# A change to a kernel

A Trainium2 kernel in raw Bass. Each change is traced through the code before it is run; then its result is given, and at the end why.

## The inputs

From the reference program:

~~~python
kernel_name = 'mk_gnn_resnorm_d4_gnn_r32_f0b73e'
~~~

The reference program's inputs, by name, type and shape:

~~~text
x: float32 [3125, 128]
src: int32 [100000]
dst: int32 [100000]
edge_attr_32: float32 [100000, 32]
edge_type_9: int32 [100000]
edge_weight: float32 [100000]
L0_gnn_W1: float32 [128, 128]
L0_gnn_b1: float32 [128]
L0_gnn_W2: float32 [128, 128]
L0_gnn_b2: float32 [128]
L1_gnn_Wq: float32 [128, 128]
L1_gnn_bq: float32 [128]
L1_gnn_Wk: float32 [128, 128]
L1_gnn_bk: float32 [128]
L1_gnn_Wv: float32 [128, 128]
L1_gnn_bv: float32 [128]
L1_gnn_We: float32 [32, 128]
L1_gnn_Wskip: float32 [128, 128]
L1_gnn_bskip: float32 [128]
L1_gnn_W1: float32 [128, 128]
L1_gnn_b1: float32 [128]
L1_gnn_W2: float32 [128, 128]
L1_gnn_b2: float32 [128]
L3_gnn_weights: float32 [3, 18, 128, 128]
L3_gnn_biases: float32 [3, 18, 128]
~~~

## The kernel

This version passes the check below. Parts that the changes do not touch are left out, as marked.

~~~python
from contextlib import ExitStack
import numpy as np
import concourse.bass as bass
from concourse import mybir
ALU = mybir.AluOpType
ACT = mybir.ActivationFunctionType
F32 = mybir.dt.float32
I32 = mybir.dt.int32
U16 = mybir.dt.uint16
BF16 = mybir.dt.bfloat16
AX = mybir.AxisListType
P = 128
D = 128
N = 3125
E = 100000
BLOCKS = -(-N // P)
ROWS = BLOCKS * P
TILES = -(-E // P)
EDGES = TILES * P
PAD_NODE = ROWS - 1
CHUNK = 5
# ... lines 22 to 24 left out
GROUP = 8
SLOTS = 64
RING = SLOTS // GROUP
ROUNDS = -(-PAIRS // (2 * GROUP))
PAIRS_PAD = ROUNDS * 2 * GROUP
PAIR_BLOCKS = -(-PAIRS_PAD // P)
PAIR_COLS = PAIR_BLOCKS * P
HEADS = 4
# ... lines 33 to 35 left out
RELATIONS = 9
RW = 2 * RELATIONS * D
HW = RELATIONS * D
PIECE = 3 * D
PIECES = HW // PIECE
REC = 4
NODES = 5
WINDOWS = ROWS // NODES
CHUNK_W = 4
REGIONS = 4
# ... lines 46 to 48 left out
W_WAYS = 4
W_GROUPS = -(-(TILES + WINDOWS - 1) // GROUP)
W_PAIRS = W_GROUPS * GROUP
W_BLOCKS = -(-W_PAIRS // P)
W_COLS = W_BLOCKS * P
SPLIT_BLOCKS = -(-SPLITS // P)
SCAT = 17
SCAT_ROUNDS = TILES // (2 * SCAT)
BIG = 1.0e30
# ... lines 58 to 63 stand in the diff
    spent = []
    def __init__(self, nc, stack):
        self.nc, self.stack = nc, stack
    @classmethod
    def clear(cls, nc):
# ... lines 69 to 71 left out
    def sb(self, name, shape, dt=F32):
        return self.stack.enter_context(self.nc.sbuf_tensor(name, shape, dt))
    def sem(self, name):
        s = self.nc.alloc_semaphore(name)
        Memory.spent.append(s)
        return s
class Chain:
    def __init__(self, eng, sem, start=0):
        self.eng, self.sem, self.start, self.n = eng, sem, start, 0
    def __call__(self, ins):
        self.n += 1
        ins.then_inc(self.sem, 1)
        self.eng.wait_ge(self.sem, self.start + self.n)
def pairs_of(ps, half, width):
    return [ps[:, (half * GROUP // 2 + j // 2) * BANK + (j % 2) * (BANK // 2):][:, 0:width] for j in range(GROUP)]
def load_and_record(nc, S, dram, w):
    with ExitStack() as stack:
        m = Memory(nc, stack)
        raw = {k: m.sb("raw_" + k, [P, TILES], I32) for k in ("src", "dst", "next", "type")}
# ... lines 91 to 95 left out
        filled, loaded, placed = m.sem("filled"), m.sem("loaded"), m.sem("placed")
        consts, packed, counted, summed, flagged = (m.sem(n) for n in (
# ... lines 98 to 100 left out
        listed, located = m.sem("listed"), m.sem("located")
        full = E // TILES
        rest = E - full * TILES
        even = full - full % 16
# ... lines 105 to 108 left out
        def _(pool):
# ... lines 110 to 113 left out
            pool.affine_select(out=S["ident"][:, :], in_=S["ident"][:, :], compare_op=ALU.is_equal, fill=0.0,
                               base=0, pattern=[[-1, P]], channel_multiplier=1).then_inc(placed, 1)
            pool.affine_select(out=S["strict"][:, :], in_=S["strict"][:, :], compare_op=ALU.is_gt, fill=0.0,
                               base=0, pattern=[[1, P]], channel_multiplier=-1).then_inc(placed, 1)
            pool.iota(S["col"][:, :], pattern=[[1, P]], base=0, channel_multiplier=0,
                      allow_small_or_imprecise_dtypes=True).then_inc(placed, 1)
            pool.iota(S["part"][:, :], pattern=[[0, 1]], base=0, channel_multiplier=1,
                      allow_small_or_imprecise_dtypes=True).then_inc(placed, 1)
            pool.wait_ge(placed, 4)
        def edge_list(eng, tile, a, start, done):
# ... lines 124 to 126 left out
            eng.dma_start(tile[full:full + 1, 0:rest - start], a[start + full * TILES:E].rearrange("(p c) -> p c", p=1)).then_inc(done, 16)
# ... lines 128 to 189 left out
            link(dve.tensor_tensor(falls[:, :], raw["dst"][:, :], raw["next"][:, :], ALU.is_gt))
# ... lines 191 to 207 left out
def sort_by_key(nc, S, name, field, keys, shift):
    with ExitStack() as stack:
# ... lines 210 to 215 left out
        at = m.sb(name + "_at", [P, TILES])
# ... lines 217 to 219 left out
        first = m.sb(name + "_first", [P, 1])
        ranked, prefixed, order, again = (m.sem(name + n) for n in ("_ranked", "_prefixed", "_order", "_again"))
        rv = S["rec"][:, :].rearrange("p (c r) -> p c r", r=REC)
        STEPS = 5
# ... lines 224 to 257 left out
def scatter_records(nc, S, name, target, attr_from=None, attr_to=None):
    with ExitStack() as stack:
        m = Memory(nc, stack)
        place = m.sb(name + "_place", [P, 2 * SCAT], I32)
        carry = m.sb(name + "_carry", [P, 2 * SCAT * REC])
        feats = m.sb(name + "_feats", [P, 2 * SCAT * EDGE_DIM]) if attr_from is not None else None
        copied = [m.sem(f"{name}_copied{h}") for h in range(2)]
        sent = [m.sem(f"{name}_sent{h}") for h in range(2)]
        fetched = [m.sem(f"{name}_fetched{h}") for h in range(2)]
        aside = m.sem(name + "_aside")
# ... lines 268 to 324 left out
RECORD_PARTS = {"index": 6, "link": 302, "l0": 70, "m0": 30, "project": 22, "maxima": 82, "weigh": 100, "m1": 42, "l2": 76, "norm": 0}
RECORD_PARTS["norm"] = TILES - sum(RECORD_PARTS.values())
def part_of(stage):
    names = list(RECORD_PARTS)
    first = sum(RECORD_PARTS[n] for n in names[:names.index(stage)])
    return first, first + RECORD_PARTS[stage]
class Stair:
    def __init__(self, m, S, name, per, pair_blocks, outputs, stored=False):
        self.name, self.per, self.blocks, self.outputs, self.stored = name, per, pair_blocks, outputs, stored
# ... lines 334 to 336 left out
        self.rows = m.sb(name + "_rows", [P, pair_blocks, P * REC])
# ... lines 338 to 344 left out
        self.count = m.sb(name + "_count", [P, pair_blocks + SPLIT_BLOCKS])
# ... lines 346 to 354 left out
        self.turned_columns = m.sb(name + "_rowsteps", [self.steps_of, P], I32)
def index_stage(nc, S, dram, tag, node_field, records, specs, send=None):
    with ExitStack() as stack:
# ... lines 358 to 360 left out
        wide = m.sb(tag + "_wide", [P, 2, widest])
        below = m.sb(tag + "_below", [P, TILES])
        ready, spread, tiled, stepped, flipped, listed = (m.sem(tag + n) for n in (
            "_iota", "_spread", "_tiled", "_stepped", "_flipped", "_listed"))
        got = [m.sem(f"{tag}_got{k}") for k in range(len(stairs))]
        order, built, turned, kept, filed, saved = (m.sem(tag + n) for n in (
# ... lines 367 to 411 left out
        def _(dve):
            link = Chain(dve, order)
            def climb_of(s, k):
# ... lines 415 to 430 left out
                steps, held_i, count = s.columns, s.held_i, s.count
# ... lines 432 to 513 left out
def sort_by_block(nc, S, dram):
    DIGITS = ((0, 12, 4096.0), (32, 6, 64.0), (64, 0, 1.0))
    ROWS3 = 96
    PIECES = [(lo, min(lo + BANK, TILES)) for lo in range(0, TILES, BANK)]
    with ExitStack() as stack:
# ... lines 519 to 529 left out
        first = m.sb("sb_first", [ROWS3, 1])
        before = m.sb("sb_before", [ROWS3, 1])
        base_i = m.sb("sb_basei", [ROWS3, TILES], I32)
        digits = m.sb("sb_digits", [ROWS3, TILES], BF16)
        place = m.sb("sb_place", [P, TILES])
# ... lines 535 to 625 left out
def send_records(pool, S, dram, stage):
    first, last = part_of(stage)
# ... lines 628 to 630 left out
def link_nodes(nc, S, dram):
    WHOLE, REST = divmod(W_GROUPS, W_WAYS)
    MAIN = KEYS // 16 * 16
    with ExitStack() as stack:
# ... lines 635 to 643 left out
        evicted, saved = ([m.sem(f"ln_{n}{r}") for r in range(REGIONS)] for n in ("evicted", "saved"))
# ... lines 645 to 647 left out
        def _(pool):
            tiles = dram["attr"].rearrange("(t e) d -> t (e d)", e=P)
            first, last = part_of("link")
# ... lines 651 to 683 left out
        def _(pe):
            pe.wait_ge(blank, 2)
            pe.sem_inc(paired, W_WAYS)
            def group(i, q):
                start = i * (W_WAYS * GROUP) + q * GROUP
                _, slots = nc.values_load_multi_w_load_instructions(
                    steps[0:1, bass.ds(start, GROUP)], engines=[mybir.EngineType.PE], min_val=0,
                    max_val=(CHUNK_W * REGIONS - 1) * 2 * P, skip_runtime_bounds_check_because="window numbers modulo the windows held")
# ... lines 692 to 704 left out
        def _(act):
# ... lines 706 to 709 left out
            with act.Fori(0, SPLITS // REGIONS) as i:
                for r in range(REGIONS):
                    ends = act.value_load(steps[0:1, bass.ds(i * REGIONS + (r + 2 * W_COLS), 1)], min_val=W_WAYS + 1,
                                          max_val=W_PAIRS // GROUP + W_WAYS)
# ... lines 714 to 720 left out
        def _(sp):
            with sp.Fori(0, SPLITS // REGIONS) as i:
                for r in range(REGIONS):
                    sp.wait_ge(evicted[r], i + 1)
                    for lo, hi in ((0, MAIN), (MAIN, KEYS)):
                        for k in range(2):
                            sp.dma_start(dram["linked"][k, bass.ds(i * (REGIONS * CHUNK_W) + r * CHUNK_W, CHUNK_W), lo:hi, :].rearrange("w k s -> k w s"),
                                         out[lo:hi, r, :].rearrange("k (w a s) -> k w a s", a=2, s=P)[:, :, k, :]).then_inc(saved[r], 16)
            for r in range(REGIONS):
                sp.wait_ge(saved[r], 64 * (SPLITS // REGIONS + 1))
def linked_sum(nc, S, dram, tag, which, weights=None, biases=None):
    WAYS = 4
    with ExitStack() as stack:
        m = Memory(nc, stack)
        links = m.sb(tag + "_links", [P, WAYS, ROWS])
        landed = [m.sem(f"{tag}_landed{q}") for q in range(WAYS)]
        degree = m.sb(tag + "_degree", [P, ROWS]) if which == 0 else None
        cleared, summed, copied, counted = (m.sem(f"{tag}_{n}") for n in ("cleared", "summed", "copied", "counted"))
        ps, half = S["ps"], ROWS // 2
        table = dram["linked"][which].rearrange("w (n h) s -> (w n) (h s)", n=NODES)
        block = stack.enter_context(nc.Block())
        def fetch(eng, lo, hi):
            for b in range(BLOCKS):
                if b >= WAYS:
                    eng.wait_ge(summed, b - WAYS + 1)
                    if which == 0:
                        eng.wait_ge(counted, b - WAYS + 1)
                eng.dma_start(links[:, b % WAYS, lo:hi], table[b * P:(b + 1) * P, lo:hi]).then_inc(landed[b % WAYS], 16)
# ... lines 749 to 756 left out
        def _(act):
            fetch(act, half, ROWS)
        @block.tensor
        def _(pe):
            pe.wait_ge(cleared, 1)
            for b in range(BLOCKS):
                pe.wait_ge(landed[b % WAYS], 32 * (b // WAYS + 1))
# ... lines 764 to 767 left out
                last.then_inc(summed, 1)
            if which == 0:
# ... lines 770 to 773 left out
                last.then_inc(summed, 1)
            pe.wait_ge(summed, BLOCKS + (which == 0))
        @block.vector
        def _(dve):
            dve.memset(ps[:, :], 0.0).then_inc(cleared, 1)
            if which == 0:
                dve.memset(degree[:, :], 0.0).then_inc(copied, 1)
                dve.wait_ge(copied, 1)
                for b in range(BLOCKS):
                    dve.wait_ge(landed[b % WAYS], 32 * (b // WAYS + 1))
# ... lines 784 to 786 left out
                dve.wait_ge(summed, BLOCKS + 1)
                dve.tensor_copy(sums[:, :, 0:D], ps[:, 0:BLOCKS * D].rearrange("p (b d) -> p b d", d=D)).then_inc(copied, 1)
                dve.tensor_copy(sums[:, :, D], ps[:, BLOCKS * D:BLOCKS * D + BLOCKS]).then_inc(copied, 1)
                dve.wait_ge(copied, 3)
        @block.gpsimd
        def _(pool):
            send_records(pool, S, dram, tag)
def load_columns(nc, S, eng, name, table, start):
    base = table * PAIR_COLS
    limits = [(BLOCKS - 1) * AW, (BLOCKS - 1) * D, (SLOTS - 1) * D]
    _, values = nc.values_load_multi_w_load_instructions(
# ... lines 798 to 811 stand in the diff
        cleared, numbered = m.sem(tag + "_cleared"), m.sem(tag + "_numbered")
        loc, ps = S[name + "_loc"], S["ps"]
        iota = ps[:, 7 * BANK:7 * BANK + P]
        area = ps[:, 7 * BANK + P:7 * BANK + P + PIECE]
        if back:
            y = m.sb(tag + "_y", [P, 2, HW])
            product, biased = m.sem(tag + "_product"), m.sem(tag + "_biased")
            saved = [m.sem(f"{tag}_saved{k}") for k in range(2)]
            s = Stair(m, S, "src", P, PAIR_BLOCKS, None)
            firsts = m.sb("si_firsts", [1, TILES])
            wide = S["rec"][:, 0:2 * PAIR_COLS].rearrange("p (n c) -> p n c", n=2)
            below = S["rec"][:, 2 * PAIR_COLS:2 * PAIR_COLS + TILES]
            tile_rows = s.rows
            full, rest = divmod(TILES, P)
# ... lines 826 to 836 stand in the diff
            return i * (RING * GROUP) + q * GROUP
# ... lines 838 to 849 stand in the diff
                even = TILES // 16 * 16
                sp.dma_start(firsts[0:1, 0:even].rearrange("o (a b) -> o a b", a=16),
                             by_src[0:even, 0:1].rearrange("(a b) o -> o a b", a=16), allow_slow_non_contiguous=True).then_inc(fetched, 16)
                sp.dma_start(firsts[0:1, even:TILES], by_src[even:TILES, 0:1].rearrange("a o -> o a"),
                             allow_slow_non_contiguous=True).then_inc(fetched, 16)
                sp.wait_ge(fetched, 32)
# ... lines 856 to 878 stand in the diff
                pool.iota(below, pattern=[[P, TILES]], base=0, channel_multiplier=0, allow_small_or_imprecise_dtypes=True).then_inc(ready, 1)
                pool.iota(s.limit[:, :], pattern=[[P * P, s.blocks]], base=P, channel_multiplier=P,
                          allow_small_or_imprecise_dtypes=True).then_inc(ready, 1)
                pool.iota(s.pair[:, :], pattern=[[P, s.blocks]], base=0, channel_multiplier=1,
                          allow_small_or_imprecise_dtypes=True).then_inc(ready, 1)
            for g in range(TILE_GROUPS):
                if back and g == ROWS_AT + RING:
                    pool.wait_ge(tiled, 1)
                    pool.nop(nofuse=True)
                    for c in range(s.blocks):
                        pool.indirect_dma_start(out=s.rows[:, c, :], out_offset=None, in_=by_src,
                                                in_offset=bass.IndirectOffsetOnAxis(ap=s.tile_i[:, c:c + 1], axis=0)).then_inc(got_rows, 16)
                freed = g - RING + 3
                if g >= RING:
# ... lines 893 to 898 stand in the diff
        def _(dve):
            if fresh:
                dve.memset(ps[:, 0:BLOCKS * D], 0.0).then_inc(cleared, 1)
            dve.tensor_copy(iota[:, :], S["col"][:, :]).then_inc(numbered, 1)
            dve.wait_ge(numbered, 1)
            def compare(q, start):
                dve.tensor_tensor(hot[:, q], iota[:, :].unsqueeze(1).to_broadcast([P, GROUP, P]),
                                  loc[:, bass.ds(start, GROUP)].unsqueeze(2).to_broadcast([P, GROUP, P]), ALU.is_equal).then_inc(heated[q], 1)
            def bias(b):
                if b >= 2:
                    dve.wait_ge(saved[b % 2], 16 * (b // 2))
                for k in range(PIECES):
                    dve.wait_ge(product, b * PIECES + k + 1)
                    dve.tensor_tensor(y[:, b % 2, k * PIECE:(k + 1) * PIECE], area,
                                      S["ms_b"][:, HW + k * PIECE:HW + (k + 1) * PIECE], ALU.add).then_inc(biased, 1)
            def climb():
# ... lines 915 to 918 left out
                for c in range(s.blocks):
                    link(dve.tensor_scalar(below, s.climb[:, :], s.limit[:, c:c + 1], 0.0, ALU.is_lt, ALU.add,
                                           accum_out=s.count[:, c:c + 1]))
                link(dve.tensor_scalar(s.tile[:, :], s.count[:, 0:s.blocks], 1.0, 1.0, ALU.max, ALU.subtract))
# ... lines 923 to 925 left out
                link(dve.tensor_scalar_min(s.held[:, :], s.blk[:, :], float(BLOCKS - 1)))
                dve.wait_ge(tiled, 1)
                link(dve.tensor_scalar(s.part_i[:, :], s.tile_i[:, :], SLOTS - 1, None, ALU.bitwise_and))
                link(dve.tensor_copy(s.blk[:, :], s.part_i[:, :]))
                for n, (source, factor) in enumerate(((s.held, AW), (s.held, D), (s.blk, D))):
# ... lines 931 to 936 stand in the diff
                                  ALU.subtract).then_inc(built, 1)
            def rows_named():
                t = tile_rows[:, :, :].rearrange("p b (e r) -> p b e r", r=REC)
                dve.wait_ge(carried, 32)
                dve.scalar_tensor_tensor(w[1][0:rest, full, :], t[0:rest, full, :, 1], float(RELATIONS),
                                         t[0:rest, full, :, 2], ALU.mult, ALU.add).then_inc(packed, 1)
# ... lines 943 to 948 stand in the diff
                    dve.wait_ge(summed[q], i + 1)
# ... lines 950 to 955 stand in the diff
                        dve.wait_ge(flipped, 1)
                        dve.tensor_copy(s.turned_columns[:, :], free[0:s.steps_of, 0:P]).then_inc(listed, 1)
                    if n == LOCAL_AT:
# ... lines 959 to 971 stand in the diff
        @block.tensor
        def _(pe):
            for q in range(WAYS):
                pe.sem_inc(summed[q], 1)
            if fresh:
                pe.wait_ge(cleared, 1)
            def landed_group(i, k, lands, pairs=GROUP):
                q = k % WAYS
                columns = load_columns(nc, S, mybir.EngineType.PE, name, 1, start_of(i, k))
# ... lines 981 to 987 stand in the diff
                last.then_inc(summed[q], 1)
            def lands_in(n):
                return max(0, min(GROUP, TILES - n * GROUP))
            def rows_of(b, n):
                pe.wait_ge(heated[n % WAYS], n // WAYS + 1)
                for k in range(PIECES):
                    if b or k:
                        pe.wait_ge(biased, b * PIECES + k)
                    pe.matmul(area, S["x_t"][:, b * D:(b + 1) * D], S["ms_w"][:, HW + k * PIECE:HW + (k + 1) * PIECE],
                              start=True, stop=True).then_inc(product, 1)
            def flatten(n):
                array, k, lo, hi = flats[n]
                pe.wait_ge(built, k + 1)
                for at in range(lo, hi, P):
                    tall = min(P, hi - at)
                    last = pe.transpose(free[:, at - lo:at - lo + tall], wide[0:tall, k, at:at + P], S["ident"][0:tall, 0:tall])
                last.then_inc(flat, 1)
                pe.wait_ge(placed, n + 1)
            if back:
                for n in range(GROUPS):
                    i, k = divmod(n, RING)
# ... lines 1009 to 1011 left out
                    if n == FLIP_AT:
                        pe.wait_ge(stepped, 1)
                        pe.transpose(free[0:s.steps_of, 0:P], s.columns[:, :], S["ident"][:, :]).then_inc(flipped, 1)
                        pe.wait_ge(listed, 1)
                    if n in flat_at:
                        flatten(flat_at[n])
            else:
                with pe.Fori(0, WHOLE) as i:
                    for k in range(RING):
                        landed_group(i, k, GROUP)
                for n in range(WHOLE * RING, GROUPS):
                    landed_group(WHOLE, n - WHOLE * RING, lands_in(n), size(n))
            for q in range(WAYS):
                pe.wait_ge(summed[q], GROUPS // WAYS + (q < GROUPS % WAYS) + 1)
def layer_norm(dve, link, S, rooted, root_of, t, out_of):
    for b in range(CHUNK):
        last = dve.bn_stats(S["stats"][:, b, :], t[:, b * D:(b + 1) * D])
# ... lines 1029 to 1031 left out
        last = dve.bn_aggr(S["moments"][:, b, :], S["stats"][:, b, :])
# ... lines 1033 to 1037 left out
        last = dve.tensor_scalar(out_of(b), t[:, b * D:(b + 1) * D], S["moments"][:, b, 0:1],
                                 S["rstd"][:, b:b + 1], ALU.subtract, ALU.mult)
# ... lines 1040 to 1042 left out
def mlp_layer(nc, S, dram, tag, first):
    with ExitStack() as stack:
# ... lines 1045 to 1055 left out
        averaged, turned, kept, hidden, active, product, biased, gelued, rooted, order, normed = (
            m.sem(f"{tag}_{n}") for n in ("averaged", "turned", "kept", "hidden", "active", "product", "biased",
# ... lines 1058 to 1142 left out
def mlp_and_linked_sum(nc, S, dram, weights, biases):
    WAYS, WIDE = 4, 4
    cuts = [0] + list(range(1, BLOCKS, WIDE)) + [BLOCKS]
    chunks = list(zip(cuts[:-1], cuts[1:]))
    with ExitStack() as stack:
# ... lines 1148 to 1153 left out
        landed = [m.sem(f"f_landed{q}") for q in range(WAYS)]
        cleared, summed, turned, kept, hidden, active, product, biased, gelued, varied, rooted, order, normed = (
# ... lines 1156 to 1160 left out
        table = dram["linked"][1].rearrange("w (n h) s -> (w n) (h s)", n=NODES)
# ... lines 1162 to 1166 left out
        def rows(name, c):
# ... lines 1168 to 1274 left out
def project(nc, S, dram):
    with ExitStack() as stack:
# ... lines 1277 to 1280 left out
        saved = [m.sem(f"qkv_saved{k}") for k in range(2)]
# ... lines 1282 to 1314 left out
        def _(dve):
            for c in range(CHUNKS):
                if c >= 2:
                    dve.wait_ge(saved[c % 2], (c // 2) * 16)
                for b in range(CHUNK):
                    at = (c * CHUNK + b) * D
# ... lines 1321 to 1335 left out
def scores(nc, S, dram):
    STEP = P // EDGE_DIM
    WAYS = 6
    STEPS = -(-PAIRS // STEP)
    WHOLE, TAIL = divmod(STEPS, WAYS)
    with ExitStack() as stack:
# ... lines 1342 to 1349 left out
        landed, featured, placed, turned, kept, heated, product, added, multiplied, scored, saved = (
            [m.sem(f"sc_{n}{h}") for h in range(WAYS)] for n in ("landed", "featured", "placed", "turned",
            "kept", "heated", "product", "added", "multiplied", "scored", "saved"))
# ... lines 1353 to 1358 left out
        def times(q):
# ... lines 1360 to 1449 left out
        def _(pe):
# ... lines 1451 to 1458 left out
            def step(i, q):
                start = i * (WAYS * STEP) + q * STEP
                _, cols = nc.values_load_multi_w_load_instructions(
                    S["dst_steps"][0:1, bass.ds(start + PAIR_COLS, STEP)], engines=[mybir.EngineType.PE], min_val=0,
                    max_val=(BLOCKS - 1) * D, skip_runtime_bounds_check_because="block numbers are counts of blocks")
# ... lines 1464 to 1486 left out
def softmax_maxima(nc, S, dram):
    L = PAIRS_PAD
    HR = HEADS * PAIR_BLOCKS
    with ExitStack() as stack:
        m = Memory(nc, stack)
        turn = m.sb("mx_turn", [P, HR, P])
        node = m.sb("mx_node", [P, L])
# ... lines 1494 to 1499 left out
        back = m.sb("mx_back", [P, HEADS, L])
# ... lines 1501 to 1508 left out
        turned, kept, stored, loaded, order, asked, told, ready, exped, shared, done = (m.sem("mx_" + n) for n in (
# ... lines 1510 to 1518 left out
        def _(pe):
# ... lines 1520 to 1524 left out
            for way in range(4):
# ... lines 1526 to 1529 left out
                src = cross[:, 0:P] if way % 2 == 0 else cross[:, 1:P + 1]
# ... lines 1531 to 1578 left out
        def _(dve):
# ... lines 1580 to 1601 left out
            def carried(way, turn_back, edge, src, out, none, meet, add):
# ... lines 1603 to 1645 left out
def weigh_values(nc, S, dram):
    WAYS, FACED = 6, 3
    OWN = GROUP - FACED
    GROUPS = -(-PAIRS // GROUP)
    WHOLE, REST = divmod(GROUPS, WAYS)
    with ExitStack() as stack:
# ... lines 1652 to 1654 left out
        landed, summed, heated, weighed = ([m.sem(f"wv_{n}{q}") for q in range(WAYS)] for n in ("landed", "summed", "hot", "weighed"))
# ... lines 1656 to 1661 left out
        def start_of(i, q):
            return i * (WAYS * GROUP) + q * GROUP
# ... lines 1664 to 1729 left out
def residual_norm(nc, S, dram, tag, light, out=None):
    with ExitStack() as stack:
# ... lines 1732 to 1736 left out
        varied, rooted, order, normed, saved = (m.sem(f"{tag}_{n}") for n in ("varied", "rooted", "order", "normed", "saved"))
# ... lines 1738 to 1766 left out
        if out is not None:
            @block.sync
            def _(sp):
                whole, cut = (BLOCKS - 1) * P, BLOCKS // 2
                for lo, hi in ((0, cut), (cut, BLOCKS - 1)):
                    sp.wait_ge(normed, hi)
                    sp.dma_start(out[lo * P:hi * P, :].rearrange("(b p) d -> p b d", p=P),
                                 S["x"][:, lo * D:hi * D].rearrange("p (b d) -> p b d", d=D)).then_inc(saved, 16)
                sp.wait_ge(normed, BLOCKS)
                sp.dma_start(out[whole:N, :], S["x"][0:N - whole, (BLOCKS - 1) * D:]).then_inc(saved, 16)
                sp.wait_ge(saved, 48)
def norm_and_messages(nc, S, dram):
    AREAS = 4
    LISTED_AT, FLAT_AT = 3, 5
    with ExitStack() as stack:
        m = Memory(nc, stack)
        y = m.sb("ms_y", [P, 3, HW])
        wide = m.sb("ms_wide", [P, PAIR_COLS])
        tile_rows = m.sb("ms_tiles", [P, PAIR_BLOCKS, P * REC])
        full, rest = divmod(TILES, P)
        turned, kept, product, biased = (m.sem("ms_" + n) for n in ("turned", "kept", "product", "biased"))
        saved = [m.sem(f"ms_saved{k}") for k in range(3)]
        carried, packed, built, flat, placed = (m.sem("ms_" + k) for k in ("carried", "packed", "built", "flat", "placed"))
# ... lines 1790 to 1799 left out
        def keep_rows(eng, b):
            eng.wait_ge(biased, (b + 1) * PIECES)
            eng.dma_start(dram["y_forward"][b * P:(b + 1) * P, :], y[:, b % 3, :]).then_inc(saved[b % 3], 16)
        @block.sync
        def _(sp):
            sp.dma_start(tile_rows[:, 0:full, :], by_dst[0:full * P, :].rearrange("(c p) r -> p c r", p=P)).then_inc(carried, 16)
            sp.dma_start(tile_rows[0:rest, full, :], by_dst[full * P:TILES, :]).then_inc(carried, 16)
            for b in range(0, BLOCKS, 2):
                keep_rows(sp, b)
            for k in range(3):
                sp.wait_ge(saved[k], 16 * ((BLOCKS + 2 - k) // 3))
# ... lines 1811 to 1814 left out
        def _(act):
            def keep(c):
                act.wait_ge(turned, c + 1)
                act.activation(S["x_t"][:, c * CW:(c + 1) * CW], ps[:, 0:CW], ACT.Copy).then_inc(kept, 1)
# ... lines 1819 to 1822 left out
            take_root(1)
            keep(0)
            for b in range(BLOCKS):
                if b % CHUNK == 0 and b // CHUNK + 2 < CHUNKS:
                    take_root(b // CHUNK + 2)
# ... lines 1828 to 1838 stand in the diff
                pe.wait_ge(normed, (c + 1) * CHUNK)
                if c:
                    pe.wait_ge(kept, c)
                for b in range(CHUNK):
                    last = pe.transpose(ps[:, b * D:(b + 1) * D], S["x"][:, c * CW + b * D:c * CW + (b + 1) * D], S["ident"][:, :])
                last.then_inc(turned, 1)
            def flatten():
                pe.wait_ge(built, 1)
                for lo in range(0, TILES, P):
                    tall = min(P, TILES - lo)
                    last = pe.transpose(flattening[:, lo:lo + tall], wide[0:tall, lo:lo + P], S["ident"][0:tall, 0:tall])
                last.then_inc(flat, 1)
            turn(0)
            pe.wait_ge(S["ms_loaded"], 32)
            for b in range(BLOCKS):
                if b % CHUNK == 0:
                    pe.wait_ge(kept, b // CHUNK + 1)
                for k in range(PIECES):
                    n = b * PIECES + k
                    if n >= AREAS:
                        pe.wait_ge(biased, n - AREAS + 1)
# ... lines 1860 to 1866 left out
        def _(dve):
            def list_rows():
                t = tile_rows[:, :, :].rearrange("p b (e r) -> p b e r", r=REC)
                w = wide[:, :].rearrange("p (b e) -> p b e", e=P)
                dve.wait_ge(carried, 32)
                dve.scalar_tensor_tensor(w[0:rest, full, :], t[0:rest, full, :, 0], float(RELATIONS),
                                         t[0:rest, full, :, 2], ALU.mult, ALU.add).then_inc(packed, 1)
                dve.wait_ge(packed, 1)
                dve.scalar_tensor_tensor(w[:, 0:full, :], t[:, 0:full, :, 0], float(RELATIONS),
                                         t[:, 0:full, :, 2], ALU.mult, ALU.add).then_inc(built, 1)
# ... lines 1877 to 1889 left out
            def back(c):
# ... lines 1891 to 1901 left out
            for b in range(BLOCKS):
# ... lines 1903 to 1906 left out
                if b >= 3:
                    dve.wait_ge(saved[b % 3], 16 * (b // 3))
                for k in range(PIECES):
                    n = b * PIECES + k
                    dve.wait_ge(product, n + 1)
                    dve.tensor_tensor(y[:, b % 3, k * PIECE:(k + 1) * PIECE], area(n),
                                      S["ms_b"][:, k * PIECE:(k + 1) * PIECE], ALU.add).then_inc(biased, 1)
                if b == LISTED_AT:
                    list_rows()
            dve.wait_ge(biased, BLOCKS * PIECES)
            dve.wait_ge(normed, BLOCKS)
            dve.wait_ge(built, 1)
def gnn_kernel(nc, ins, out):
    def scratch(name, shape, dt=F32):
        return nc.dram_tensor(name, shape, dt, kind="Internal").ap()
    dram = {
        "rec_by_dst": scratch("rec_by_dst", [EDGES, REC]), "rec_by_src": scratch("rec_by_src", [EDGES, REC]),
        "attr": scratch("attr", [EDGES, EDGE_DIM]), "attr_given": scratch("attr_given", [EDGES, EDGE_DIM]),
        "attr_pairs": scratch("attr_pairs", [PAIR_COLS, P, EDGE_DIM]),
        "linked": scratch("linked", [2, WINDOWS, KEYS, P]), "loc": scratch("loc", [PAIR_COLS, P]),
        "node": scratch("node", [PAIR_COLS * P + P]), "src_firsts": scratch("src_firsts", [TILES]), "kv": scratch("kv", [ROWS, 2 * D]),
# ... lines 1928 to 1931 left out
    with ExitStack() as stack:
        m = Memory(nc, stack)
        S = {
            "ident": m.sb("ident", [P, P]), "strict": m.sb("strict", [P, P]), "ones": m.sb("ones", [P, P]),
            "col": m.sb("col", [P, P]), "part": m.sb("part", [P, 1]), "flag": m.sb("flag_i", [1, 1], I32),
            "x": m.sb("x_rows", [P, BLOCKS * D]),
            "dst_loc": m.sb("dst_loc", [P, PAIR_COLS]), "d_src": m.sb("d_src", [P, PAIR_COLS], I32),
            "dst_steps": m.sb("dst_steps", [1, 3 * PAIR_COLS], I32),
            "w_l0": m.sb("w_l0", [P, 2 * D]), "w_qkvs": m.sb("w_qkvs", [P, 4 * D]), "w_l1": m.sb("w_l1", [P, 2, D]),
            "w_e": m.sb("w_e", [P, 4 * D]), "b_col": m.sb("b_col", [P, 2]), "b_row": m.sb("b_row", [P, 6 * D]),
            "rec": m.sb("rec", [P, TILES * REC]), "pos": m.sb("pos", [P, TILES], I32),
# ... lines 1943 to 1945 left out
        with ExitStack() as first:
            f = Memory(nc, first)
# ... lines 1948 to 1951 left out
            unsorted = nc.values_load(S["flag"][0:1, 0:1], min_val=0, max_val=EDGES)
            with nc.If(unsorted > 0):
                for eng in (nc.gpsimd, nc.scalar, nc.tensor, nc.vector, nc.sync):
                    eng.nop(nofuse=True)
                sort_by_key(nc, S, "bydst", 1, ROWS, 0)
                scatter_records(nc, S, "bydst", dram["rec_by_dst"], dram["attr_given"], dram["attr"])
                reload_records(nc, S, dram)
            with ExitStack() as joined:
# ... lines 1960 to 1963 left out
                S["win_steps"] = j.sb("win_steps", [1, (2 * W_BLOCKS + SPLIT_BLOCKS) * P], I32)
                S["dst_tile"] = j.sb("pair_tiles", [P, PAIR_BLOCKS], I32)
                index_stage(nc, S, dram, "ix", 1, dram["rec_by_dst"],
                            [("win", NODES, W_BLOCKS, [(S["win_lo"], "low"), (S["win_key"], "key"), (S["win_w"], "weight")]),
                             ("dst", P, PAIR_BLOCKS, [(S["dst_loc"], "local"), (S["d_src"], "source")], True)],
                            send="index")
# ... lines 1970 to 1983 left out
        Memory.clear(nc)
        tables = [dram[k].rearrange("n (r d) -> (n r) d", d=D) for k in ("y_forward", "y_back")]
        with ExitStack() as last:
            r = Memory(nc, last)
# ... lines 1988 to 2001 stand in the diff
        "L1_gnn_bskip", "L1_gnn_W1", "L1_gnn_b1", "L1_gnn_W2", "L1_gnn_b2", "L3_gnn_weights", "L3_gnn_biases"]
def kernel(**inputs):
    import numpy as _np
    import concourse.bacc as _bacc
# ... lines 2006 to 2009 left out
    for name in _INS:
        a = _np.ascontiguousarray(inputs[name])
        arrays[f"in_{name}_dram"] = a
        aps[name] = nc.dram_tensor(f"in_{name}_dram", a.shape, _mybir.dt.from_np(a.dtype), kind="ExternalInput").ap()
    out = nc.dram_tensor("out_0_dram", (N, D), F32, kind="ExternalOutput").ap()
# ... lines 2015 to 2017 left out
~~~

## The check

Each version is built for the chip and then run in the instruction-level simulator with its race detector on. The run must end, and the outputs must be finite and agree with the reference within bounds. A version can fail by a data race, a semaphore race, a deadlock, NaN or inf, wrong values, a read of memory that it has not written, or a refusal by the build. The simulator fills memory that was never written with NaN and refuses most reads of bytes that still belong to an earlier tile.

## Change 1, to the kernel above

~~~diff
--- before.py
+++ after.py
@@ -58,6 +58,7 @@
 NOWHERE = 2 * EDGES
 EPS = 1e-5
 BANK = 512
+HELPED = 6
 assert 2 * GROUP * (RING - 4) >= BLOCKS - 1 + GROUP and PAIRS_PAD % 24 == 0 and PAIRS_PAD + 2 * GROUP <= PAIR_COLS and BLOCKS % CHUNK == 0 and TILES % (2 * SCAT) == 0
 assert ROWS % NODES == 0 and KEYS <= P and SPLITS % REGIONS == 0 and REGIONS * REGION <= 8 * BANK and CHUNK_W * (REGIONS - 1) >= GROUP
 class Memory:
@@ -798,14 +799,20 @@
         S[name + "_steps"][0:1, bass.ds(start + base, GROUP)], engines=[eng], min_val=0, max_val=limits[table],
         skip_runtime_bounds_check_because="counts of blocks and tiles, capped when they were made")
     return values
-def gather_sum(nc, S, dram, tag, name, table, index, fresh=True, back=False):
+def gather_sum(nc, S, dram, tag, name, table, index, rows, fresh=True, back=False):
     width, WAYS = D, 4
     GROUPS = -(-PAIRS // GROUP)
     TILE_GROUPS = -(-TILES // GROUP)
     WHOLE, REST = divmod(GROUPS, RING)
+    HELPERS = {"act": RING // 2 - 1, "sp": RING - 1}
+    QUARTER = P // 4
+    assert WHOLE % 2 == 0 and SLOTS * 2 == P and WHOLE * SLOTS <= HELPED * P
     with ExitStack() as stack:
         m = Memory(nc, stack)
         got = m.sb(tag + "_got", [P, SLOTS * D])
+        aside = {e: m.sb(f"{tag}_aside_{e}", [P, 2 * D]) for e in HELPERS}
+        fetched_rows = {e: [m.sem(f"{tag}_rows_{e}{h}") for h in range(2)] for e in HELPERS}
+        handed = {e: m.sem(f"{tag}_handed_{e}") for e in HELPERS}
         hot = m.sb(tag + "_hot", [P, WAYS, GROUP, P])
         landed = [m.sem(f"{tag}_landed{q}") for q in range(RING)]
         summed, heated = ([m.sem(f"{tag}_{n}{q}") for q in range(WAYS)] for n in ("summed", "hot"))
@@ -826,11 +833,12 @@
             fetched, stored, carried, ready, climbing, tiled, got_rows, stepped, flipped, listed, order, packed, built, flat, placed, filed = (
                 m.sem("si_" + k) for k in ("fetched", "stored", "carried", "ready", "climbing", "tiled", "gotrows", "stepped", "flipped",
                                            "listed", "order", "packed", "built", "flat", "placed", "filed"))
+            copied = m.sem("si_copied")
             by_src = dram["rec_by_src"].rearrange("(t e) r -> t (e r)", e=P)
             free = ps[:, 6 * BANK + P:7 * BANK]
             flats = [(array, k, lo, min(lo + 3 * P, cols)) for k, (array, cols) in enumerate(((S["src_loc"], PAIR_COLS), (S["s_msg"], TILES)))
                      for lo in range(0, cols, 3 * P)]
-            CLIMB_AT, ROWS_AT, FLIP_AT, LOCAL_AT, NAMED_AT, ROWS_BEFORE = 3, 8, 6, 24, 30, 8
+            CLIMB_AT, ROWS_AT, FLIP_AT, LOCAL_AT, NAMED_AT = 3, 8, 5, 24, 36
             flat_at = {(LOCAL_AT, NAMED_AT)[f[1]] + 2 + f[2] // (3 * P): k for k, f in enumerate(flats)}
         block = stack.enter_context(nc.Block())
         def start_of(i, q):
@@ -838,12 +846,51 @@
         beside = {(15 * b) // 4: b for b in range(BLOCKS)} if back else {}
         def size(n):
             return min(GROUP, PAIRS - n * GROUP)
-        def keep_rows(eng, k, first, last):
-            for b in range(first + k, last, 2):
-                eng.wait_ge(biased, (b + 1) * PIECES)
-                eng.dma_start(dram["y_back"][b * P:(b + 1) * P, :], y[:, k, :]).then_inc(saved[k], 16)
-            if last == BLOCKS:
-                eng.wait_ge(saved[k], 16 * ((BLOCKS + 1 - k) // 2))
+        def helper_of(n):
+            return [e for e, k in HELPERS.items() if n < WHOLE * RING and n % RING == k]
+        def tile_of(e, k):
+            return k * SLOTS + HELPERS[e] * GROUP + GROUP - 1
+        helped = {tile_of(e, k) for e in HELPERS for k in range(WHOLE)}
+        def fetch_rows(eng, e, kind, i, h, lo, hi):
+            p = tile_of(e, h)
+            for at in range(lo, hi, GROUP):
+                _, named = nc.values_load_multi_w_load_instructions(
+                    rows[p:p + 1, bass.ds(i * P + at, GROUP)], engines=[kind], min_val=0, max_val=ROWS * RELATIONS - 1,
+                    skip_runtime_bounds_check_because="row numbers are node times relations plus type")
+                for j in range(GROUP):
+                    eng.dma_start(aside[e][at + j:at + j + 1, h * D:(h + 1) * D],
+                                  table[bass.ds(named[j], 1), :]).then_inc(fetched_rows[e][h], 16)
+        def rows_and_tables(eng, e, kind, k):
+            stored = 0
+            for n in range(4 * WHOLE):
+                i, h = divmod(n // 4, 2)
+                while (stored * 2 + k < BLOCKS and (15 * (2 * stored + k)) // 8 + 2 <= n
+                       and (15 * (2 * stored + k)) // 4 + 1 < n // 4 * RING + HELPERS[e]):
+                    keep_rows(eng, k, 2 * stored + k)
+                    stored += 1
+                if e == "sp" and n == 6:
+                    eng.wait_ge(listed, 1)
+                    eng.dma_start(S["src_steps"][0:1, :].rearrange("o (c p) -> o c p", p=P), s.turned_columns[:, :]).then_inc(filed, 16)
+                if e == "sp" and n == 14:
+                    eng.wait_ge(built, 1)
+                    eng.dma_start(tile_rows[:, 0:full, :], by_src[0:full * P, :].rearrange("(c p) r -> p c r", p=P)).then_inc(carried, 16)
+                    eng.dma_start(tile_rows[0:rest, full, :], by_src[full * P:TILES, :]).then_inc(carried, 16)
+                if n % 4 == 0 and n >= 8:
+                    eng.wait_ge(handed[e], n // 4 - 1)
+                fetch_rows(eng, e, kind, i, h, n % 4 * QUARTER, (n % 4 + 1) * QUARTER)
+            for b in range(2 * stored + k, BLOCKS, 2):
+                keep_rows(eng, k, b)
+            eng.wait_ge(saved[k], 16 * ((BLOCKS + 1 - k) // 2))
+        def rows_alone(eng, e, kind):
+            for h in range(2):
+                fetch_rows(eng, e, kind, 0, h, 0, P)
+            with eng.Fori(1, WHOLE // 2) as i:
+                for h in range(2):
+                    eng.wait_ge(handed[e], i * 2 + (h - 1))
+                    fetch_rows(eng, e, kind, i, h, 0, P)
+        def keep_rows(eng, k, b):
+            eng.wait_ge(biased, (b + 1) * PIECES)
+            eng.dma_start(dram["y_back"][b * P:(b + 1) * P, :], y[:, k, :]).then_inc(saved[k], 16)
         @block.sync
         def _(sp):
             if back:
@@ -856,23 +903,16 @@
                 sp.dma_start(dram["src_firsts"].rearrange("(a n) -> a n", a=1), firsts[:, :]).then_inc(stored, 16)
                 sp.wait_ge(stored, 16)
                 sp.dma_start(s.climb[:, :], dram["src_firsts"].rearrange("(a n) -> a n", a=1).to_broadcast([P, TILES])).then_inc(climbing, 16)
-                keep_rows(sp, 0, 0, ROWS_BEFORE)
-                sp.wait_ge(listed, 1)
-                sp.dma_start(S["src_steps"][0:1, :].rearrange("o (c p) -> o c p", p=P), s.turned_columns[:, :]).then_inc(filed, 16)
-                sp.wait_ge(built, 1)
-                sp.dma_start(tile_rows[:, 0:full, :], by_src[0:full * P, :].rearrange("(c p) r -> p c r", p=P)).then_inc(carried, 16)
-                sp.dma_start(tile_rows[0:rest, full, :], by_src[full * P:TILES, :]).then_inc(carried, 16)
-                keep_rows(sp, 0, ROWS_BEFORE, BLOCKS)
+                rows_and_tables(sp, "sp", mybir.EngineType.SP, 0)
                 sp.wait_ge(filed, 16)
+            else:
+                rows_alone(sp, "sp", mybir.EngineType.SP)
         @block.scalar
         def _(act):
             if back:
-                keep_rows(act, 1, 0, ROWS_BEFORE)
-                for n, (array, k, lo, hi) in enumerate(flats):
-                    act.wait_ge(flat, n + 1)
-                    act.activation(array[:, lo:hi], free[:, 0:hi - lo], ACT.Copy).then_inc(placed, 1)
-                keep_rows(act, 1, ROWS_BEFORE, BLOCKS)
-                act.wait_ge(placed, len(flats))
+                rows_and_tables(act, "act", mybir.EngineType.Activation, 1)
+            else:
+                rows_alone(act, "act", mybir.EngineType.Activation)
         @block.gpsimd
         def _(pool):
             if back:
@@ -893,6 +933,8 @@
                     pool.wait_ge(summed[freed % WAYS], freed // WAYS + 2)
                     pool.nop(nofuse=True)
                 for c in range(g * GROUP, min((g + 1) * GROUP, TILES)):
+                    if c in helped:
+                        continue
                     pool.indirect_dma_start(out=got[:, (c % SLOTS) * D:(c % SLOTS + 1) * D], out_offset=None, in_=table,
                                             in_offset=bass.IndirectOffsetOnAxis(ap=index[:, c:c + 1], axis=0)).then_inc(landed[g % RING], 16)
         @block.vector
@@ -931,6 +973,14 @@
                     link(dve.tensor_scalar_mul(s.columns[:, n * s.blocks:(n + 1) * s.blocks], source[:, :], float(factor)))
                 dve.engine_nop().then_inc(stepped, 1)
             w = [wide[:, k, :].rearrange("p (b e) -> p b e", e=P) for k in range(2)] if back else None
+            def hand(e, h, count):
+                at = tile_of(e, 0) * D
+                dve.wait_ge(fetched_rows[e][h], count)
+                dve.tensor_copy(got[:, at:at + D], aside[e][:, h * D:(h + 1) * D]).then_inc(handed[e], 1)
+            def place(n):
+                array, k, lo, hi = flats[n]
+                dve.wait_ge(flat, n + 1)
+                dve.tensor_copy(array[:, lo:hi], free[:, 0:hi - lo]).then_inc(placed, 1)
             def locals_of():
                 dve.wait_ge(got_rows, 16 * s.blocks)
                 dve.tensor_tensor(w[0], s.fields[:, :, :, 0], s.base[:, :].unsqueeze(2).to_broadcast([P, s.blocks, P]),
@@ -943,6 +993,8 @@
                 dve.wait_ge(packed, 1)
                 dve.scalar_tensor_tensor(w[1][:, 0:full, :], t[:, 0:full, :, 1], float(RELATIONS),
                                          t[:, 0:full, :, 2], ALU.mult, ALU.add).then_inc(built, 1)
+                dve.wait_ge(built, 2)
+                dve.tensor_copy(S["s_rows"][:, :], wide[:, 1, 0:HELPED * P]).then_inc(copied, 1)
             if back:
                 for n in range(GROUPS):
                     i, q = divmod(n, WAYS)
@@ -950,6 +1002,11 @@
                     compare(q, n * GROUP)
                     if n - 1 in beside:
                         bias(beside[n - 1])
+                    for e in helper_of(n):
+                        k = n // RING
+                        hand(e, k % 2, (k // 2 + 1) * (16 * P))
+                    if n - 1 in flat_at:
+                        place(flat_at[n - 1])
                     if n == CLIMB_AT:
                         climb()
                     if n == FLIP_AT + 1:
@@ -959,13 +1016,16 @@
                         locals_of()
                     if n == NAMED_AT:
                         rows_named()
-                dve.wait_ge(built, 2)
+                dve.wait_ge(copied, 1)
                 dve.wait_ge(listed, 1)
+                dve.wait_ge(placed, len(flats))
             else:
-                with dve.Fori(0, WHOLE) as i:
-                    for k in range(RING):
-                        dve.wait_ge(summed[k % WAYS], i * (RING // WAYS) + (k // WAYS + 1))
-                        compare(k % WAYS, start_of(i, k))
+                with dve.Fori(0, WHOLE // 2) as i:
+                    for k in range(2 * RING):
+                        dve.wait_ge(summed[k % WAYS], i * (2 * RING // WAYS) + (k // WAYS + 1))
+                        compare(k % WAYS, i * (2 * RING * GROUP) + k * GROUP)
+                        for e in helper_of(k):
+                            hand(e, k // RING, (i + 1) * (16 * P))
                 for k in range(REST):
                     dve.wait_ge(summed[k % WAYS], (WHOLE * RING + k) // WAYS + 1)
                     compare(k % WAYS, start_of(WHOLE, k))
@@ -981,7 +1041,10 @@
                 slots = load_columns(nc, S, mybir.EngineType.PE, name, 2, start_of(i, k))
                 pe.wait_ge(heated[q], i * (RING // WAYS) + (k // WAYS + 1))
                 if lands:
-                    pe.wait_ge(landed[k], i * (16 * GROUP) + 16 * lands)
+                    own = k in HELPERS.values()
+                    pe.wait_ge(landed[k], i * (16 * (GROUP - own)) + 16 * (lands - own))
+                for e in helper_of(k):
+                    pe.wait_ge(handed[e], i + 1)
                 for j in range(pairs):
                     last = pe.matmul(ps[:, bass.ds(columns[j], width)], hot[:, q, j, :], got[:, bass.ds(slots[j], width)],
                                      start=False, stop=True, skip_group_check=True)
@@ -1828,11 +1891,13 @@
                 if b % CHUNK == 1 and b + CHUNK < BLOCKS:
                     keep(b // CHUNK + 1)
                 if b == FLAT_AT:
+                    act.wait_ge(built, 1)
+                    act.activation(S["d_rows"][:, :], wide[:, 0:HELPED * P], ACT.Copy).then_inc(placed, 1)
                     act.wait_ge(flat, 1)
                     act.activation(S["d_msg"][:, :], flattening, ACT.Copy).then_inc(placed, 1)
                 if b % 2:
                     keep_rows(act, b)
-            act.wait_ge(placed, 1)
+            act.wait_ge(placed, 2)
         @block.tensor
         def _(pe):
             def turn(c):
@@ -1988,14 +2053,15 @@
             S["src_loc"] = r.sb("src_loc", [P, PAIR_COLS])
             S["d_msg"], S["s_msg"] = (r.sb(n, [P, TILES], I32) for n in ("d_msg", "s_msg"))
             S["src_steps"] = r.sb("src_steps", [1, 3 * PAIR_COLS], I32)
+            S["d_rows"], S["s_rows"] = (r.sb(n, [P, HELPED * P], I32) for n in ("d_rows", "s_rows"))
             with ExitStack() as third:
                 t = Memory(nc, third)
                 S["ms_w"], S["ms_b"], S["x_t"] = (t.sb("ms_" + n, [P, width]) for n, width in (("w", RW), ("b", RW), ("xT", ROWS)))
                 S["ms_loaded"] = t.sem("ms_loaded")
                 mlp_and_linked_sum(nc, S, dram, ins["L3_gnn_weights"], ins["L3_gnn_biases"])
                 norm_and_messages(nc, S, dram)
-                gather_sum(nc, S, dram, "g3", "dst", tables[0], S["d_msg"], back=True)
-            gather_sum(nc, S, dram, "g4", "src", tables[1], S["s_msg"], fresh=False)
+                gather_sum(nc, S, dram, "g3", "dst", tables[0], S["d_msg"], S["d_rows"], back=True)
+            gather_sum(nc, S, dram, "g4", "src", tables[1], S["s_msg"], S["s_rows"], fresh=False)
         residual_norm(nc, S, dram, "n3", False, out=out)
 _INS = ["x", "src", "dst", "edge_attr_32", "edge_type_9", "edge_weight", "L0_gnn_W1", "L0_gnn_b1", "L0_gnn_W2", "L0_gnn_b2",
         "L1_gnn_Wq", "L1_gnn_bq", "L1_gnn_Wk", "L1_gnn_bk", "L1_gnn_Wv", "L1_gnn_bv", "L1_gnn_We", "L1_gnn_Wskip",
~~~

### Trace

1. The hunks in order.
 - `HELPED = 6`.
 - `gather_sum` takes `rows` and gains `HELPERS`, two asserts, SBUF `aside` [P, 2*D] per helper, and semaphores `fetched_rows` and `handed`.
 - `copied` is added. `FLIP_AT` goes 6 to 5, `NAMED_AT` 30 to 36, and `ROWS_BEFORE` goes.
 - `helper_of`, `tile_of`, `fetch_rows`, `rows_and_tables` and `rows_alone` are new; `keep_rows` now stores one block.
 - The sync and scalar blocks call these. The scalar copies out of `free` move to the vector engine as `place`.
 - Pool skips `helped` tiles.
 - The vector engine gains `hand`, `place`, the copy to `s_rows`, and a two-round loop for g4.
 - The tensor engine waits for fewer `landed` counts and for `handed`.
 - `norm_and_messages` fills `d_rows`, and the last count of `placed` becomes 2.
 - `d_rows` and `s_rows` [P, 768] are allocated and passed.

2. Sizes. TILES = 782, BLOCKS = 25, ROWS = 3200, TILE_GROUPS = 98. The line defining PAIRS is left out, but asserts bound it. `PAIRS_PAD % 24 == 0` with PAIRS_PAD = 16*ROUNDS makes ROUNDS a multiple of 3. Every tile needs at least one pair, so PAIRS >= 782 and ROUNDS >= 49, hence ROUNDS >= 51 and PAIRS >= 801. `PAIRS_PAD + 2 * GROUP <= PAIR_COLS` is no upper bound by itself, but `WHOLE * SLOTS <= HELPED * P` gives WHOLE <= 12. So GROUPS is between 101 and 103, WHOLE = 12 and REST >= 5. With the natural 806 pairs GROUPS = 101 and REST = 5.

3. Do the row lists name the right rows? `wide` is viewed "p (b e)", so row p of block b lists tile b*128+p. `tile_of("act", k)` = 64k+31 and `tile_of("sp", k)` = 64k+63. For k = 0: partition 31, columns 0 to 127. For k = 5: tile 351 = 2*128+95, and h = 1, i = 2 give partition 95, columns 256 on. For k = 11 on sp: tile 767, partition 127, columns 640 to 767, inside 768. These agree. `d_rows` is written after `act.wait_ge(built, 1)`, following both writes of `wide`. `s_rows` is written after `dve.wait_ge(built, 2)`, and g3 ends on `dve.wait_ge(copied, 1)`. The Trainium skill does not say whether a register load may start at partition 31.

4. Fetch counts. Each k issues 128 DMAs on `fetched_rows[e][h]`, which is 2048. `hand` waits (k//2+1)*2048: 2048 for k = 0, 6144 for k = 5, 12288 for k = 11. Could a later fetch fill the count early? The fetch for k waits for `handed[e]` >= k-1, which is the hand of k-2, the previous user of that half. The total waited for is therefore everything issued on that semaphore. In `rows_alone` the wait is 2i+h-1 = k-1, the same rule. `aside` is protected by the same wait.

5. Does `hand` overwrite a slot still being read? It writes slot 31 or 63 at group n = 8k+3 or 8k+7, after `summed[q]` >= n//4+1, which means group n-4 is finished. For tile 95 over tile 31, n = 11, so pairs through 63 are done. Tile 31 is used no later than pair 31+24 = 55 under the 806-pair form. The slot is free.

6. Can the stores on sync and scalar block the fetches? A store of block b is issued only when (15b)//4+1 < 8*(n//4)+H, so the bias iteration comes before the hand whose fetch follows. At step 6 sync waits for `listed`, set at group 6, while its next hand is at group 15. At step 14 it waits for `built` 1, set at group 24, before its hand at 31. The other direction: bias(b) needs block b-2 stored, and the hands sync waits for before that store lie about two rounds earlier. For b = 8, block 6 goes at n = 13 or a little later, after the hands of k <= 1, at most group 15, against bias at group 31. No cycle here.

7. `place`: the tensor engine does `flatten` at groups 26 to 28 and 38 to 40 and then waits for `placed`. The vector engine places in the next iteration, whose `summed` wait concerns group n-4. This is ordered, and bank 6 is not shared at once because the tensor engine stands on `placed`.

8. `landed` counts. Pool skips one tile in groups with n%8 of 3 or 7 for n < 96, so 7 increments of 16 per round. The tensor engine waits i*112 + 16*(8-1) for k in {3, 7}. For i = 0, 112; for i = 11, 1344. They match. In the last partial round n = 96 has 8 lands, n = 97 has 6 and n = 98 on has 0, where `if lands` skips the wait.

9. `handed` on the tensor engine. The lines are `for e in helper_of(k): pe.wait_ge(handed[e], i + 1)`, outside `if lands`. The argument is k, the position in the ring, not the group number. `helper_of(n)` tests `n < WHOLE * RING and n % RING == k`; with 3 it always sees 3 < 96 and returns ["act"], whatever i is. First trip: i = 0, k = 3 waits for 1, met by the hand at group 3. Middle: i = 6 waits for 7, met at group 51. Round 11: waits for 12, met at group 91. Last: group 99 is i = 12, k = 3, so the wait is `handed["act"]` >= 13.

10. Is there a thirteenth hand? In g3 the vector loop calls `helper_of(n)` with the real n; for n = 99, 99 < 96 is false, so nothing is handed. There are 12 hands. In g4 the loop runs WHOLE//2 = 6 trips with k in 0 to 15, giving hands at 3 and 11, so 12 again. The `REST` loop only waits and compares. `handed` has no other increment and is new in each `gather_sum`.

11. Is group 99 reached? In g4 the printed line `landed_group(WHOLE, n - WHOLE * RING, lands_in(n), size(n))` runs for n = 96 to GROUPS-1 >= 100, so k = 3 occurs. In g3 the call itself is left out, but it follows `i, k = divmod(n, RING)` over the same range, so the same wait probably stands there. The tensor engine then stops, `summed[3]` never gets its last increment, and the final waits cannot end.

12. Weighing. The addressing, counts, slot reuse and store order close. The wait for a thirteenth hand fails on every schedule, surely in g4 and most likely already in g3. A build refusal of the odd-partition register loads is possible but unsupported. The forecast is a hang: the tensor engine waits for ever for `handed["act"]` to reach 13.

Verdict before the run: it deadlocks (chance of passing: 3 in 100).

### Result

The version deadlocked.

~~~text
DeadlockException: Deadlock detected!
simulate(): machine quiescent with 5 timeline(s) still parked — deadlock:
  The program has branches, so an instruction said to be still to come may never run.
  Core 0: PE is stuck at I-67805 (FusedRegOps, just before kernel.py:1049): g3_handed_act (Sem139) is 12 and must be >= 13. Everything found on this core that adds to it has run; DVE I-40523 (TensorCopy, kernel.py:979) is the last in program order.
  Core 0: ACT is stuck at I-51679 (EventSemaphore, just before kernel.py:857): barrier_Pool_Activation_PE_DVE_SP_release (Sem97) is 0 and must be >= 1. PL I-51688 (EventSemaphore, just before kernel.py:938) would add 4, but comes 1 instruction after I-51687, where PL is stuck; 2 more instructions would add to it.
  Core 0: DVE is stuck at I-51683 (EventSemaphore, just before kernel.py:944): barrier_Pool_Activation_PE_DVE_SP_release (Sem97) is 0 and must be >= 1. PL I-51688 (EventSemaphore, just before kernel.py:938) would add 4, but comes 1 instruction after I-51687, where PL is stuck; 2 more instructions would add to it.
  Core 0: PL is stuck at I-51687 (EventSemaphore, just after kernel.py:938): barrier_Pool_Activation_PE_DVE_SP_gather (Sem96) is 3 and must be >= 4. PE I-51680 (Drain) would add 1, but comes 33 instructions after I-67805, where PE is stuck; 8 more instructions would add to it.
  ... the rest is left out
~~~

## Trying a fix

Steps 9 to 11 found this fault. PE is parked on `g3_handed_act` at 12, needing 13, after every DVE increment ran. The repair must drop the wait where no helped tile lands; `if lands` already decides that, and serves both g3 and g4.

~~~diff
--- before.py
+++ after.py
@@ -1044,6 +1044,6 @@
                     own = k in HELPERS.values()
                     pe.wait_ge(landed[k], i * (16 * (GROUP - own)) + 16 * (lands - own))
-                for e in helper_of(k):
-                    pe.wait_ge(handed[e], i + 1)
+                    for e in helper_of(k):
+                        pe.wait_ge(handed[e], i + 1)
                 for j in range(pairs):
                     last = pe.matmul(ps[:, bass.ds(columns[j], width)], hot[:, q, j, :], got[:, bass.ds(slots[j], width)],
~~~

Group 99 has no landing tiles, so its wait disappears; rounds 0 to 11 land 8 tiles in every group and keep theirs, 12 waits for 12 hands. Groups 96 and 97 sit at ring positions 0 and 1, which have no helper. The new risk is g4, which the hang hid: its looped fetches and hands run for the first time. Their counts, 2048 per trip and `i * 2 + (h - 1)`, agree, so passing is likely. Chance of passing: 88 in 100.

The patched version passed the check.

The pass confirms that both `gather_sum` runs end with correct output; the patched version was not run on a chip. The patch cures the fault: a group into which no tile lands has no hand to wait for, and groups that receive a helped tile keep their wait, so no overlap and no part of the change is given up. The g3 call of `landed_group` is left out, so that `if lands` also skips the wait of group 99 there could not be read from the printed code; the pass bears it out, since a wait for a thirteenth hand would still hang. The patched `helper_of(k)` still receives the ring position, so its test `n < WHOLE * RING` still excludes nothing; `if lands` does that work at these sizes.

## Why change 1 failed

A wait above the total of all increments never passes; this comes from the code and the message. The Trainium skill's page on debugging hangs lists unsatisfiable semaphore waits among the causes of hangs, so a chip would hang too (not run). Before the change the only wait on fetched tiles here was the one on `landed`, which stands under `if lands:` and is skipped in groups without tiles.

The trace in hindsight. Steps 9 and 10 decided it. One detail of step 1 is false: it counts two asserts, where the diff adds one `assert` in `gather_sum` that joins three conditions; nothing later rests on that count. Step 11 rested on a left-out line for the g3 call of `landed_group`; the message shows that the hang does come already in g3. The sizes in step 2 were bounded without the line for PAIRS, and the 12 hands agree with them. Step 3 left open whether a register load may start at partition 31; the patched version keeps those loads in `fetch_rows`, so build and simulator accept them, while a chip is not run. The slot margin in step 5 used the 806-pair form, which is a guess; the pass of the patched version raises no objection to it.

To carry over. When a change adds a wait inside a body called with a loop trip and a ring position, recount its target for the partial last round against the total of all increments. A guard written for the full group number may exclude nothing when it is given the position; another condition must then skip the groups that it was meant to exclude.
